# Layer-normalised linear attention followed by a top-2 mixture-of-experts feed-forward block

A Trainium2 kernel in raw Bass, and a series of changes to it. Each change is traced through the code, then its result is given.

The kernel works in two phases on one core, with a separate instruction stream for each engine and semaphores between them. In the first phase `run_groups` walks NG groups of four 128-token tiles as a software pipeline: each slot normalises and projects group `ga` while it finishes attention, residual, second normalisation, top-2 routing and row scatter for group `gb`, with `xn`, `qk`, `row` and `slot` double-buffered. The vector engine then builds tables that map each of NS row blocks to an expert and to a place in `xs`. In the second phase `run_slots` loads each block into one of eight `xt` buffers, transposes it, runs the two expert matmuls with a Gelu between them, and scatters `y` into `ys`; the matmul outputs alternate between two PSUM banks. Last, the vector engine adds the two gated expert rows to `x2`, and the sync queue stores the result.

## The inputs

The reference program's inputs, by name, type and shape:

~~~text
L0_attn_x: float32 [16, 256, 128]
L0_attn_Wq: float32 [128, 128]
L0_attn_bq: float32 [128]
L0_attn_Wk: float32 [128, 128]
L0_attn_bk: float32 [128]
L0_attn_Wv: float32 [128, 128]
L0_attn_bv: float32 [128]
L0_attn_Wo: float32 [128, 128]
L0_attn_bo: float32 [128]
L0_attn_m: float32 [16]
L0_ffn_Wg: float32 [8, 128]
L0_ffn_w1: float32 [8, 128, 512]
L0_ffn_b1: float32 [8, 512]
L0_ffn_w2: float32 [8, 512, 128]
L0_ffn_b2: float32 [8, 128]
~~~

## The kernel

This version passes the check below.

~~~python
from contextlib import ExitStack
import numpy as np
import concourse.bass as bass
from concourse import mybir
P = 128
F32 = mybir.dt.float32
BF16 = mybir.dt.bfloat16
I32 = mybir.dt.int32
ALU = mybir.AluOpType
ACT = mybir.ActivationFunctionType
AX = mybir.AxisListType.X
LN_EPS = 1e-5
L2_EPS = 1e-12
def moe_block(nc, x, Wq, bq, Wk, bk, Wv, bv, Wo, bo, m, Wg, w1, b1, w2, b2, out, xs, ys):
    NB, S, D = x.shape
    HEADS = m.shape[0]
    HD = D // HEADS
    E, _, F = w1.shape
    FC = F // P
    K = 2
    T = NB * S
    NT = T // P
    G = 4
    NG = NT // G
    BG = G * P // S
    TB = S // P
    REGION = T + P
    ROW = D + 1
    NS = K * NT + E
    U = 8
    SENT_OUT = K * T
    assert D == P and NS % U == 0 and NG % 2 == 0 and NG >= 4 and E == NG
    x_v = x.rearrange("b (u p) f -> p (b u) f", p=P)
    out_v = out.rearrange("b (u p) f -> p (b u) f", p=P)
    ys_v = ys.rearrange("(k t p) f -> p k t f", k=K, p=P)
    with ExitStack() as ctx:
        def sb(name, shape, dt=F32):
            return ctx.enter_context(nc.sbuf_tensor(name, shape, dt))
        def pb(name, shape, dt=F32):
            return ctx.enter_context(nc.psum_tensor(name, shape, dt))
        def sem(name):
            return ctx.enter_context(nc.semaphore(name))
        xin = sb("xin", [P, NT, D])
        x2 = sb("x2", [P, NT, D])
        w1s = sb("w1s", [P, E, F])
        w2s = sb("w2s", [P, E, FC, D])
        b2bc = sb("b2bc", [P, E, D])
        bobc = sb("bobc", [P, D])
        wqk = sb("wqk", [P, 2 * D])
        wv = sb("wv", [P, D])
        wo = sb("wo", [P, D])
        wgrow = sb("wgrow", [E, D])
        wgT = sb("wgT", [P, E])
        brow = sb("brow", [1, 3 * D])
        b1row = sb("b1row", [1, E, F])
        mcol = sb("mcol", [P, 1])
        ident = sb("ident", [P, P])
        headmask = sb("headmask", [P, P])
        negmean = sb("negmean", [P, P])
        onerow = sb("onerow", [1, P])
        tri = sb("tri", [P, P], BF16)
        ones = sb("ones", [P, P], BF16)
        eps = sb("eps", [P, 1])
        rev = sb("rev", [P, G, E])
        revi = sb("revi", [P, G, E], I32)
        regbase = sb("regbase", [P, G, E])
        regbasei = sb("regbasei", [P, G, E], I32)
        dest = sb("dest", [P, NT, K], I32)
        sidx = sb("sidx", [1, NS])
        sidxi = sb("sidxi", [1, NS], I32)
        padrow = sb("padrow", [P, ROW])
        stats = sb("stats", [P, G, 6])
        sv = sb("sv", [P, G, 2])
        md = sb("md", [P, G])
        var = sb("var", [P, G])
        std = sb("std", [P, G])
        rstd = sb("rstd", [P, G])
        mms = sb("mms", [P, G])
        xn = sb("xn", [P, 2, G, D])
        xnT = sb("xnT", [P, G, P])
        sq = sb("sq", [P, G * 2 * HEADS, HD])
        n2 = sb("n2", [P, G * 2 * HEADS])
        nrm = sb("nrm", [P, G * 2 * HEADS])
        rn = sb("rn", [P, G * 2 * HEADS])
        qk = sb("qk", [P, 2, G, 2 * D])
        qT = sb("qT", [P, G, P])
        xk = sb("xk", [P, BG * D])
        mt = sb("mt", [P, BG * D])
        gm = sb("gm", [P, BG * D])
        stats2 = sb("stats2", [P, G, 6])
        sv2 = sb("sv2", [P, G, 2])
        md2 = sb("md2", [P, G])
        var2 = sb("var2", [P, G])
        std2 = sb("std2", [P, G])
        rstd2 = sb("rstd2", [P, G])
        mms2 = sb("mms2", [P, G])
        row = sb("row", [P, 2, G, K, ROW])
        x2T = sb("x2T", [P, G, P])
        logit = sb("logit", [P, NT, E])
        top = sb("top", [P, K, NT])
        eq = sb("eq", [P, G, E])
        key = sb("key", [P, G, E])
        kmax = sb("kmax", [P, G])
        sel = sb("sel", [P, G, K, E])
        rest = sb("rest", [P, G, E])
        mask = sb("mask", [P, G, E], BF16)
        msum = sb("msum", [P, E])
        seen = sb("seen", [P, E], BF16)
        pos = sb("pos", [P, G, E])
        spos = sb("spos", [P, G, K, E])
        slot = sb("slot", [P, 2, G, K], I32)
        cnt = sb("cnt", [1, E])
        cnti = sb("cnti", [1, E], I32)
        tilesi = sb("tilesi", [1, E], I32)
        tiles = sb("tiles", [1, E])
        tend = sb("tend", [1, E])
        tinc = sb("tinc", [1, E])
        past = sb("past", [1, NS, E])
        pinc = sb("pinc", [1, NS, E])
        esum = sb("esum", [1, NS])
        rsum = sb("rsum", [1, NS])
        etab = sb("etab", [1, NS], I32)
        rtab = sb("rtab", [1, NS], I32)
        ptab = sb("ptab", [1, E], I32)
        onee = sb("onee", [1, E])
        scratch = sb("scratch", [1, 2])
        dlog = sb("dlog", [P, NT, E])
        elog = sb("elog", [P, NT, E])
        dtop = sb("dtop", [P, NT])
        etop = sb("etop", [P, NT])
        esm = sb("esm", [P, NT])
        gate = sb("gate", [P, K, NT])
        xt = sb("xt", [P, U, ROW])
        xT = sb("xT", [P, 2, P])
        h = sb("h", [P, 2, F])
        hT = sb("hT", [P, 2, FC, P])
        y = sb("y", [P, U, D])
        yback = sb("yback", [P, 2, K, G, D])
        psX = pb("psX", [P, 512])
        psQK = pb("psQK", [P, 1024])
        psQ = pb("psQ", [P, 512])
        psKV = pb("psKV", [P, 512])
        psG = pb("psG", [P, 512])
        psO = pb("psO", [P, 512])
        psW = pb("psW", [P, 512])
        psXK, psMT = psKV[:, 0:BG * D], psKV[:, BG * D:2 * BG * D]
        psGM = psG[:, 0:BG * D]
        psL = psG[:, 256:256 + G * E].rearrange("p (g e) -> p g e", g=G)
        psPos = psG[:, 320:320 + G * E].rearrange("p (g e) -> p g e", g=G)
        psCnt = psG[0:1, 384:384 + E]
        psXT = [psX[:, 0:P], psW[:, 0:P]]
        psH = [psQK[:, 0:F], psQK[:, 512:512 + F]]
        psHT = [psQ, psKV]
        psY = [psO[:, 0:D], psG[:, 0:D]]
        s_xin = [sem(f"s_xin{i}") for i in range(3)]
        s_wa = sem("s_wa")
        s_wb = sem("s_wb")
        s_w2 = sem("s_w2")
        s_zero = sem("s_zero")
        s_const = sem("s_const")
        s_iota = sem("s_iota")
        s_cf = sem("s_cf")
        s_ea = sem("s_ea")
        s_eb = sem("s_eb")
        s_hm = sem("s_hm")
        s_pw = sem("s_pw")
        s_w = sem("s_w")
        s_wg = sem("s_wg")
        s_bo = sem("s_bo")
        s_st = sem("s_st")
        s_hf = sem("s_hf")
        s_hf2 = sem("s_hf2")
        s_mv = sem("s_mv")
        s_std = sem("s_std")
        s_rstd = sem("s_rstd")
        s_xn = sem("s_xn")
        s_psX = sem("s_psX")
        s_xnT = sem("s_xnT")
        s_psQK = sem("s_psQK")
        s_sq = sem("s_sq")
        s_n2r = sem("s_n2r")
        s_n2 = sem("s_n2")
        s_nrm = sem("s_nrm")
        s_rn = sem("s_rn")
        s_qk = sem("s_qk")
        s_psQ = sem("s_psQ")
        s_psXK = sem("s_psXK")
        s_qT = sem("s_qT")
        s_xk = sem("s_xk")
        s_psMT = sem("s_psMT")
        s_mt = sem("s_mt")
        s_psGM = sem("s_psGM")
        s_gm = sem("s_gm")
        s_psO = sem("s_psO")
        s_x2 = sem("s_x2")
        s_st2 = sem("s_st2")
        s_mv2 = sem("s_mv2")
        s_std2 = sem("s_std2")
        s_rstd2 = sem("s_rstd2")
        s_row = sem("s_row")
        s_psR = sem("s_psR")
        s_x2T = sem("s_x2T")
        s_psW = sem("s_psW")
        s_w1 = sem("s_w1")
        s_psL = sem("s_psL")
        s_xb = sem("s_xb")
        s_rt = sem("s_rt")
        s_sp = sem("s_sp")
        s_carry = sem("s_carry")
        s_mask = sem("s_mask")
        s_psPos = sem("s_psPos")
        s_seen = sem("s_seen")
        s_pos = sem("s_pos")
        s_slot = sem("s_slot")
        s_scat = [sem(f"s_scat{i}") for i in range(2)]
        s_cnt = sem("s_cnt")
        s_tb = sem("s_tb")
        s_tab = sem("s_tab")
        s_pad = sem("s_pad")
        s_dlog = sem("s_dlog")
        s_elog = sem("s_elog")
        s_gt = sem("s_gt")
        s_gate = sem("s_gate")
        s_xt = [sem(f"s_xt{i}") for i in range(U)]
        s_psXT = sem("s_psXT")
        s_xT = sem("s_xT")
        s_psH = sem("s_psH")
        s_h = sem("s_h")
        s_psHT = sem("s_psHT")
        s_hT = sem("s_hT")
        s_psY = sem("s_psY")
        s_y = sem("s_y")
        s_back = [sem(f"s_back{i}") for i in range(U)]
        s_yb = [sem(f"s_yb{i}") for i in range(2)]
        s_o1 = sem("s_o1")
        s_o = sem("s_o")
        s_out = sem("s_out")
        block = ctx.enter_context(nc.Block())
        def after(eng, s, v):
            if not isinstance(v, int) or v > 0:
                eng.wait_ge(s, v)
        def run_groups(eng, slot_of):
            slot_of(0, None, None, None)
            slot_of(1, 0, 0, 0)
            slot_of(2, 1, 1, 0)
            with eng.Fori(1, NG // 2 - 1) as i:
                slot_of(i * 2 + 1, i * 2, 0, i)
                slot_of(i * 2 + 2, i * 2 + 1, 1, i)
            slot_of(NG - 1, NG - 2, 0, NG // 2 - 1)
            slot_of(None, NG - 1, 1, NG // 2 - 1)
        def run_slots(eng, one):
            for b in range(U):
                one(b, b, 0)
            with eng.Fori(1, NS // U - 1) as i:
                for b in range(U):
                    one(i * U + b, b, i)
            for b in range(U):
                one(NS - U + b, b, NS // U - 1)
        def tiles_of(t, g):
            return t[:, bass.ds(g * G, G)]
        @block.sync
        def _(sp):
            sp.dma_start(xin[:, 0:G, :], x_v[:, 0:G, :]).then_inc(s_xin[0], 16)
            sp.dma_start(wqk[:, 0:D], Wq).then_inc(s_wa, 16)
            sp.dma_start(wqk[:, D:2 * D], Wk).then_inc(s_wa, 16)
            sp.dma_start(wv[:], Wv).then_inc(s_wa, 16)
            sp.dma_start(wo[:], Wo).then_inc(s_wa, 16)
            sp.dma_start(wgrow[:], Wg).then_inc(s_wa, 16)
            sp.dma_start(xin[:, G:2 * G, :], x_v[:, G:2 * G, :]).then_inc(s_xin[1], 16)
            sp.dma_start(xin[:, 2 * G:NT, :], x_v[:, 2 * G:NT, :]).then_inc(s_xin[2], 16)
            sp.dma_start(b1row[:], b1.rearrange("e f -> (e f)").rearrange("(a e f) -> a e f", a=1, e=E)).then_inc(s_wb, 16)
            sp.dma_start(w1s[:], w1.rearrange("e d f -> d e f")).then_inc(s_wb, 16)
            sp.dma_start(w2s[:], w2.rearrange("e (c p) d -> p e c d", p=P)).then_inc(s_w2, 16)
            sp.dma_start(b2bc[:], b2.partition_broadcast(P)).then_inc(s_w2, 16)
            sp.wait_ge(s_zero, 2)
            sp.dma_start(xs[E * REGION:E * REGION + P, :], padrow[:]).then_inc(s_pad, 16)
            sp.wait_ge(s_tab, 1)
            with sp.Fori(0, E) as e:
                r = sp.value_load(ptab[0:1, bass.ds(e, 1)], min_val=0, max_val=E * REGION - P)
                sp.dma_start(xs[bass.ds(r, P), :], padrow[:]).then_inc(s_pad, 16)
            sp.wait_ge(s_pad, 16 * (E + 1))
            for p in range(2):
                sp.wait_ge(s_scat[p], 16 * G * K * NG // 2)
            def load(s, b, i):
                after(sp, s_back[b], 16 * i)
                r = sp.value_load(rtab[0:1, bass.ds(s, 1)], min_val=0, max_val=E * REGION)
                sp.dma_start(xt[:, b, :], xs[bass.ds(r, P), :]).then_inc(s_xt[b], 16)
            run_slots(sp, load)
            for b in range(U):
                sp.wait_ge(s_back[b], 16 * (NS // U))
            for c in range(2):
                for k in range(K):
                    sp.dma_start(yback[:, c, k], ys_v[:, k, c * G:(c + 1) * G, :]).then_inc(s_yb[c], 16)
            def give(c, p, more):
                sp.wait_ge(s_o, c + 1)
                sp.dma_start(out_v[:, bass.ds(c * G, G), :], tiles_of(x2, c)).then_inc(s_out, 16)
                if more:
                    for k in range(K):
                        sp.dma_start(yback[:, p, k], ys_v[:, k, bass.ds(c * G + 2 * G, G), :]).then_inc(s_yb[p], 16)
            with sp.Fori(0, NG // 2 - 1) as i:
                give(i * 2, 0, True)
                give(i * 2 + 1, 1, True)
            give(NG - 2, 0, False)
            give(NG - 1, 1, False)
            sp.wait_ge(s_out, 16 * NG)
        @block.gpsimd
        def _(pool):
            pool.memset(ident[:], 0.0)
            pool.memset(headmask[:], 1.0)
            pool.memset(tri[:], 1.0)
            pool.memset(padrow[:], 0.0)
            pool.memset(ones[:], 1.0)
            pool.memset(negmean[:], -1.0 / D)
            pool.memset(onerow[:], 1.0 / D)
            pool.memset(eps[:], LN_EPS)
            pool.memset(onee[:], 1.0)
            pool.memset(scratch[:], 0.0)
            pool.memset(seen[:], 0.0).then_inc(s_zero, 1)
            pool.wait_ge(s_zero, 1)
            pool.affine_select(out=ident[:], in_=ident[:], compare_op=ALU.not_equal, fill=1.0, base=0,
                               pattern=[[-1, P]], channel_multiplier=1)
            pool.affine_select(out=tri[:], in_=tri[:], compare_op=ALU.is_ge, fill=0.0, base=-1,
                               pattern=[[1, P]], channel_multiplier=-1)
            hm = headmask[:].rearrange("p (h d) -> p h d", h=HEADS)
            pool.affine_select(out=hm, in_=hm, compare_op=ALU.is_ge, fill=0.0, base=0,
                               pattern=[[-HD, HEADS], [0, HD]], channel_multiplier=1).then_inc(s_const, 1)
            pool.wait_ge(s_const, 1)
            pool.affine_select(out=hm, in_=hm, compare_op=ALU.is_ge, fill=0.0, base=HD - 1,
                               pattern=[[HD, HEADS], [0, HD]], channel_multiplier=-1).then_inc(s_const, 1)
            pool.iota(padrow[:, D:ROW].bitcast(I32), pattern=[[0, 1]], base=SENT_OUT,
                      channel_multiplier=0).then_inc(s_zero, 1)
            pool.iota(revi[:], pattern=[[0, G], [-1, E]], base=E, channel_multiplier=0)
            pool.iota(regbasei[:], pattern=[[0, G], [REGION, E]], base=0, channel_multiplier=0)
            pool.iota(dest[:], pattern=[[P, NT], [T, K]], base=0, channel_multiplier=1)
            pool.iota(sidxi[:], pattern=[[1, NS]], base=0, channel_multiplier=0).then_inc(s_iota, 1)
            xs_bound = pool.to_reg(E * REGION - 1)
            ys_bound = pool.to_reg(K * T - 1)
            def carry_wait(n):
                after(pool, s_carry, n)
                pool.tensor_tensor(scratch[0:1, 1:2], scratch[0:1, 0:1], scratch[0:1, 0:1], ALU.add).then_inc(s_carry, 1)
            def slot_of(ga, gb, p, i):
                if ga is not None:
                    for c in range(3):
                        if isinstance(ga, int) and ga == c:
                            pool.wait_ge(s_xin[c], 16)
                    if not isinstance(ga, int):
                        pool.wait_ge(s_xin[2], 16)
                    if isinstance(ga, int) and ga == 0:
                        pool.wait_ge(s_bo, 16)
                    pool.tensor_tensor(tiles_of(x2, ga), tiles_of(xin, ga),
                                       bobc[:].unsqueeze(1).to_broadcast([P, G, D]), ALU.add).then_inc(s_xb, 1)
                if gb is not None:
                    pool.wait_ge(s_slot, gb + 1)
                    carry_wait(gb)
                    for j in range(G):
                        for k in range(K):
                            pool.indirect_dma_start(
                                out=xs, out_offset=bass.IndirectOffsetOnAxis(ap=slot[:, p, j, k:k + 1], axis=0),
                                in_=row[:, p, j, k, :], in_offset=None,
                                bounds_check=xs_bound, oob_is_err=False).then_inc(s_scat[p], 16)
            run_groups(pool, slot_of)
            def put(s, b, i):
                pool.wait_ge(s_y, s + 1)
                carry_wait(s + NG)
                pool.indirect_dma_start(
                    out=ys, out_offset=bass.IndirectOffsetOnAxis(ap=xt[:, b, D:ROW].bitcast(I32), axis=0),
                    in_=y[:, b, :], in_offset=None,
                    bounds_check=ys_bound, oob_is_err=False).then_inc(s_back[b], 16)
            run_slots(pool, put)
        @block.tensor
        def _(pe):
            def centred(dst, src, bias):
                mm = pe.matmul(dst, negmean[:], src, start=True, stop=bias is None)
                if bias is not None:
                    mm = pe.matmul(dst, onerow[:], bias, start=False, stop=True)
                return mm
            pe.wait_ge(s_zero, 2)
            pe.wait_ge(s_const, 2)
            pe.wait_ge(s_wa, 16 * 5)
            pe.wait_ge(s_ea, 16 * 3)
            pe.transpose(psW[:, 0:E], wgrow[:], ident[0:E, 0:E]).then_inc(s_pw, 1)
            centred(psQK[:, 0:2 * D], wqk[:], brow[0:1, 0:2 * D])
            centred(psO[:, 0:D], wv[:], brow[0:1, 2 * D:3 * D]).then_inc(s_pw, 1)
            pe.wait_ge(s_wg, 1)
            centred(psG[:, 0:E], wgT[:], None).then_inc(s_pw, 1)
            def slot_of(ga, gb, p, i):
                pa = 0 if gb is None else 1 - p if ga is not None else None
                if gb is not None:
                    pe.wait_ge(s_qk, gb + 1)
                    after(pe, s_x2T, gb)
                    for j in range(G):
                        mm = pe.transpose(psQ[:, j * P:(j + 1) * P], qk[:, p, j, 0:D], ident[:])
                    mm.then_inc(s_psQ, 1)
                    after(pe, s_mt, gb)
                    for b in range(BG):
                        for u in range(TB):
                            mm = pe.matmul(psXK[:, b * D:(b + 1) * D], xn[:, p, b * TB + u, :],
                                           qk[:, p, b * TB + u, D:2 * D], start=u == 0, stop=u == TB - 1)
                    mm.then_inc(s_psXK, 1)
                    pe.wait_ge(s_xk, gb + 1)
                    if isinstance(gb, int) and gb == 0:
                        pe.wait_ge(s_w, 2)
                    pe.matmul(psMT, wv[:], xk[:], start=True, stop=True).then_inc(s_psMT, 1)
                if ga is not None:
                    pe.wait_ge(s_xn, ga + 1)
                    after(pe, s_xnT, ga)
                    for j in range(G):
                        mm = pe.transpose(psX[:, j * P:(j + 1) * P], xn[:, pa, j, :], ident[:])
                    mm.then_inc(s_psX, 1)
                if gb is not None:
                    pe.wait_ge(s_mt, gb + 1)
                    after(pe, s_pos, gb)
                    for b in range(BG):
                        mm = pe.matmul(psGM[:, b * D:(b + 1) * D], mt[:, b * D:(b + 1) * D], wo[:],
                                       start=True, stop=True)
                    mm.then_inc(s_psGM, 1)
                if ga is not None:
                    pe.wait_ge(s_xnT, ga + 1)
                    if isinstance(ga, int) and ga == 0:
                        pe.wait_ge(s_w, 2)
                    after(pe, s_qk, ga)
                    for j in range(G):
                        mm = pe.matmul(psQK[:, j * 2 * D:(j + 1) * 2 * D], xnT[:, j, :], wqk[:], start=True, stop=True)
                    mm.then_inc(s_psQK, 1)
                if gb is not None:
                    pe.wait_ge(s_qT, gb + 1)
                    pe.wait_ge(s_gm, gb + 1)
                    after(pe, s_x2, gb)
                    for j in range(G):
                        mm = pe.matmul(psO[:, j * D:(j + 1) * D], qT[:, j, :], gm[:, j // TB * D:(j // TB + 1) * D],
                                       start=True, stop=True)
                    mm.then_inc(s_psO, 1)
                    if isinstance(gb, int) and gb == 0:
                        pe.wait_ge(s_wb, 32)
                        pe.wait_ge(s_w, 3)
                    after(pe, s_w1, gb)
                    centred(psW[:], w1s[:, bass.ds(gb, 1), :], b1row[0:1, bass.ds(gb, 1), :]).then_inc(s_psW, 1)
                    pe.wait_ge(s_row, gb + 1)
                    for j in range(G):
                        mm = pe.transpose(psQ[:, j * P:(j + 1) * P], row[:, p, j, 0, 0:D], ident[:])
                    mm.then_inc(s_psR, 1)
                    pe.wait_ge(s_x2T, gb + 1)
                    for j in range(G):
                        mm = pe.matmul(psL[:, j, :], x2T[:, j, :], wgT[:], start=True, stop=True)
                    mm.then_inc(s_psL, 1)
                    pe.wait_ge(s_mask, gb + 1)
                    pe.matmul(psPos, tri[:], mask[:], start=True, stop=False)
                    for j in range(G - 1):
                        pe.matmul(psPos[:, j + 1:G, :], ones[:], mask[:, j:j + 1, :].to_broadcast([P, G - 1 - j, E]),
                                  start=False, stop=False)
                    pe.matmul(psPos, ones[:], seen[:].unsqueeze(1).to_broadcast([P, G, E]),
                              start=False, stop=True).then_inc(s_psPos, 1)
            run_groups(pe, slot_of)
            pe.wait_ge(s_seen, NG)
            pe.matmul(psCnt, ones[:, 0:1], seen[:], start=True, stop=True).then_inc(s_cnt, 1)
            pe.wait_ge(s_tab, 1)
            pe.wait_ge(s_w1, E)
            pe.wait_ge(s_w2, 32)
            def expert(s):
                return pe.value_load(etab[0:1, bass.ds(s, 1)], min_val=0, max_val=E - 1)
            def turn_in(s, b, i):
                q = b % 2
                pe.wait_ge(s_xt[b], (i + 1) * 16)
                after(pe, s_xT, s - 1)
                pe.transpose(psXT[q], xt[:, b, 0:D], ident[:]).then_inc(s_psXT, 1)
            def up(s, b):
                q = b % 2
                e = expert(s)
                pe.wait_ge(s_xT, s + 1)
                after(pe, s_h, s - 1)
                pe.matmul(psH[q], xT[:, q, :], w1s[:, bass.ds(e, 1), :], start=True, stop=True).then_inc(s_psH, 1)
            def turn_h(s, b):
                q = b % 2
                pe.wait_ge(s_h, s + 1)
                after(pe, s_hT, s - 1)
                for c in range(FC):
                    mm = pe.transpose(psHT[q][:, c * P:(c + 1) * P], h[:, q, c * P:(c + 1) * P], ident[:])
                mm.then_inc(s_psHT, 1)
            def down(s, b):
                q = b % 2
                e = expert(s)
                pe.wait_ge(s_hT, s + 1)
                after(pe, s_y, s - 1)
                for c in range(FC):
                    mm = pe.matmul(psY[q], hT[:, q, c, :], w2s[:, bass.ds(e, 1), c, :],
                                   start=c == 0, stop=c == FC - 1)
                mm.then_inc(s_psY, 1)
            turn_in(0, 0, 0)
            turn_in(1, 1, 0)
            up(0, 0)
            def one(s, b, i):
                last = isinstance(s, int)
                if not (last and s + 2 >= NS):
                    turn_in(s + 2, (b + 2) % U, i + (b + 2) // U)
                if not (last and s + 1 >= NS):
                    up(s + 1, (b + 1) % U)
                turn_h(s, b)
                if not (last and s == 0):
                    down(s - 1, (b - 1) % U)
            run_slots(pe, one)
            down(NS - 1, U - 1)
        @block.scalar
        def _(act):
            act.dma_start(brow[0:1, 0:D], bq.rearrange("(a f) -> a f", a=1)).then_inc(s_ea, 16)
            act.dma_start(brow[0:1, D:2 * D], bk.rearrange("(a f) -> a f", a=1)).then_inc(s_ea, 16)
            act.dma_start(brow[0:1, 2 * D:3 * D], bv.rearrange("(a f) -> a f", a=1)).then_inc(s_ea, 16)
            act.dma_start(bobc[:], bo.partition_broadcast(P)).then_inc(s_bo, 16)
            act.dma_start(mcol[:], m.rearrange("(h a) -> h a", a=1).to_broadcast([HEADS, HD])).then_inc(s_hm, 16)
            act.wait_ge(s_hm, 16)
            act.activation(mcol[:], mcol[:], ACT.Exp, scale=-1.0).then_inc(s_eb, 1)
            act.wait_ge(s_eb, 3)
            act.activation(mcol[:], mcol[:], ACT.Exp, scale=-float(np.log(S))).then_inc(s_eb, 1)
            def slot_of(ga, gb, p, i):
                if ga is not None:
                    act.wait_ge(s_mv, ga + 1)
                    act.activation(std[:], var[:], ACT.Sqrt, bias=eps[:, 0:1], scale=1.0 / D).then_inc(s_std, 1)
                if gb is not None:
                    act.wait_ge(s_psQ, gb + 1)
                    act.copy(qT[:], psQ[:].rearrange("p (g t) -> p g t", g=G)).then_inc(s_qT, 1)
                if ga is not None:
                    act.wait_ge(s_psX, ga + 1)
                    act.copy(xnT[:], psX[:].rearrange("p (g t) -> p g t", g=G)).then_inc(s_xnT, 1)
                if gb is not None:
                    act.wait_ge(s_psGM, gb + 1)
                    act.copy(gm[:], psGM).then_inc(s_gm, 1)
                if ga is not None:
                    act.wait_ge(s_psQK, ga + 1)
                    after(act, s_n2, ga)
                    act.activation(sq[:].rearrange("p a d -> p (a d)"), psQK[:], ACT.Square).then_inc(s_sq, 1)
                if gb is not None:
                    act.wait_ge(s_mv2, gb + 1)
                    act.activation(std2[:], var2[:], ACT.Sqrt, bias=eps[:, 0:1], scale=1.0 / D).then_inc(s_std2, 1)
                if ga is not None:
                    act.wait_ge(s_n2, ga + 1)
                    act.activation(nrm[:], n2[:], ACT.Sqrt).then_inc(s_nrm, 1)
                if gb is not None:
                    act.wait_ge(s_psR, gb + 1)
                    act.copy(x2T[:], psQ[:].rearrange("p (g t) -> p g t", g=G)).then_inc(s_x2T, 1)
            run_groups(act, slot_of)
            act.wait_ge(s_dlog, 1)
            act.activation(elog[:], dlog[:], ACT.Exp)
            act.activation(etop[:], dtop[:], ACT.Exp).then_inc(s_elog, 1)
            def xin_T(s, b):
                act.wait_ge(s_psXT, s + 1)
                after(act, s_psH, s - 1)
                act.copy(xT[:, b % 2, :], psXT[b % 2]).then_inc(s_xT, 1)
            def one(s, b, i):
                if not (isinstance(s, int) and s + 1 >= NS):
                    xin_T(s + 1, b + 1)
                act.wait_ge(s_psH, s + 1)
                after(act, s_psHT, s - 1)
                act.activation(h[:, b % 2, :], psH[b % 2], ACT.Gelu).then_inc(s_h, 1)
            xin_T(0, 0)
            run_slots(act, one)
        @block.vector
        def _(dve):
            dve.wait_ge(s_iota, 1)
            dve.tensor_copy(rev[:], revi[:])
            dve.tensor_copy(regbase[:], regbasei[:])
            dve.tensor_copy(sidx[:], sidxi[:]).then_inc(s_cf, 1)
            def weights():
                dve.wait_ge(s_pw, 1)
                dve.tensor_copy(wgT[:], psW[:, 0:E]).then_inc(s_wg, 1)
                dve.wait_ge(s_pw, 2)
                dve.tensor_tensor(wqk[:], psQK[:, 0:2 * D], wqk[:], ALU.add).then_inc(s_w, 1)
                dve.tensor_tensor(wv[:], psO[:, 0:D], wv[:], ALU.add).then_inc(s_w, 1)
                dve.wait_ge(s_pw, 3)
                dve.tensor_tensor(wgT[:], psG[:, 0:E], wgT[:], ALU.add).then_inc(s_w, 1)
                dve.wait_ge(s_eb, 1)
                dve.tensor_scalar(mcol[:], mcol[:], 1.0, None, ALU.add).then_inc(s_eb, 1)
                dve.wait_ge(s_eb, 2)
                dve.reciprocal(mcol[:], mcol[:]).then_inc(s_eb, 1)
                dve.wait_ge(s_eb, 4)
                dve.wait_ge(s_const, 2)
                dve.tensor_scalar(headmask[:], headmask[:], mcol[:, 0:1], None, ALU.mult).then_inc(s_cf, 1)
            def halves(src, g, st, s_stats):
                for j in range(G):
                    b = dve.bn_stats(st[:, j, :], tiles_of(src, g)[:, j, :])
                b.then_inc(s_stats, 1)
            def moments(st, sv, md, var, s_stats, s_half, s_done, n):
                dve.wait_ge(s_stats, n)
                dve.tensor_tensor(sv[:], st[:, :, 1:3], st[:, :, 4:6], ALU.add)
                dve.tensor_tensor(md[:], st[:, :, 1], st[:, :, 4], ALU.subtract).then_inc(s_half, 1)
                dve.wait_ge(s_half, 2 * n - 1)
                dve.tensor_tensor(md[:], md[:], md[:], ALU.mult).then_inc(s_half, 1)
                dve.wait_ge(s_half, 2 * n)
                dve.scalar_tensor_tensor(out=var[:], in0=md[:], scalar=D / 4.0, in1=sv[:, :, 1],
                                         op0=ALU.mult, op1=ALU.add).then_inc(s_done, 1)
            def centre(mms, rstd, sv, std, s_done):
                dve.reciprocal(rstd[:], std[:])
                dve.scalar_tensor_tensor(out=mms[:], in0=sv[:, :, 0], scalar=0.5, in1=std[:],
                                         op0=ALU.mult, op1=ALU.subtract).then_inc(s_done, 1)
            def first_argmax(values, gb, k, waits):
                r0 = waits
                best = top[:, k, bass.ds(gb * G, G)]
                dve.tensor_reduce(best, values, AX, ALU.max).then_inc(s_rt, 1)
                dve.wait_ge(s_rt, r0 + 1)
                dve.tensor_tensor(eq[:], values, best.unsqueeze(2).to_broadcast([P, G, E]),
                                  ALU.is_equal).then_inc(s_rt, 1)
                dve.wait_ge(s_rt, r0 + 2)
                dve.tensor_tensor(key[:], eq[:], rev[:], ALU.mult).then_inc(s_rt, 1)
                dve.wait_ge(s_rt, r0 + 3)
                dve.tensor_reduce(kmax[:], key[:], AX, ALU.max).then_inc(s_rt, 1)
                dve.wait_ge(s_rt, r0 + 4)
                dve.tensor_tensor(sel[:, :, k, :], key[:], kmax[:].unsqueeze(2).to_broadcast([P, G, E]),
                                  ALU.is_equal).then_inc(s_rt, 1)
                dve.wait_ge(s_rt, r0 + 5)
            def slot_of(ga, gb, p, i):
                pa = 0 if gb is None else 1 - p if ga is not None else None
                if ga is not None:
                    if isinstance(ga, int):
                        dve.wait_ge(s_xin[min(ga, 2)], 16)
                    else:
                        dve.wait_ge(s_xin[2], 16)
                    halves(xin, ga, stats, s_st)
                    moments(stats, sv, md, var, s_st, s_hf, s_mv, ga + 1)
                if isinstance(ga, int) and ga == 0:
                    weights()
                if gb is not None:
                    dve.wait_ge(s_psXK, gb + 1)
                    dve.tensor_copy(xk[:], psXK).then_inc(s_xk, 1)
                if ga is not None:
                    dve.wait_ge(s_std, ga + 1)
                    centre(mms, rstd, sv, std, s_rstd)
                    dve.wait_ge(s_rstd, ga + 1)
                    for j in range(G):
                        b = dve.tensor_scalar(xn[:, pa, j, :], tiles_of(xin, ga)[:, j, :], mms[:, j:j + 1],
                                              rstd[:, j:j + 1], ALU.subtract, ALU.mult)
                    b.then_inc(s_xn, 1)
                if gb is not None:
                    dve.wait_ge(s_psMT, gb + 1)
                    if isinstance(gb, int) and gb == 0:
                        dve.wait_ge(s_cf, 2)
                    dve.tensor_tensor(mt[:].rearrange("p (b f) -> p b f", b=BG),
                                      psMT.rearrange("p (b f) -> p b f", b=BG),
                                      headmask[:].unsqueeze(1).to_broadcast([P, BG, D]), ALU.mult).then_inc(s_mt, 1)
                    dve.wait_ge(s_psO, gb + 1)
                    dve.wait_ge(s_xb, gb + 1)
                    dve.tensor_tensor(tiles_of(x2, gb), psO[:].rearrange("p (g f) -> p g f", g=G),
                                      tiles_of(x2, gb), ALU.add).then_inc(s_x2, 1)
                if ga is not None:
                    if gb is not None:
                        dve.wait_ge(s_x2, gb + 1)
                    dve.wait_ge(s_sq, ga + 1)
                    dve.tensor_reduce(n2[:], sq[:], AX, ALU.add).then_inc(s_n2r, 1)
                if gb is not None:
                    dve.wait_ge(s_x2, NG) if ga is None else None
                    halves(x2, gb, stats2, s_st2)
                    moments(stats2, sv2, md2, var2, s_st2, s_hf2, s_mv2, gb + 1)
                if ga is not None:
                    dve.wait_ge(s_n2r, ga + 1)
                    dve.tensor_scalar(n2[:], n2[:], L2_EPS * L2_EPS, None, ALU.max).then_inc(s_n2, 1)
                if gb is not None:
                    dve.wait_ge(s_std2, gb + 1)
                    centre(mms2, rstd2, sv2, std2, s_rstd2)
                    dve.wait_ge(s_rstd2, gb + 1)
                    after(dve, s_scat[p], i * 16 * G * K)
                    for j in range(G):
                        dve.tensor_scalar(row[:, p, j, :, 0:D],
                                          tiles_of(x2, gb)[:, j:j + 1, :].to_broadcast([P, K, D]),
                                          mms2[:, j:j + 1], rstd2[:, j:j + 1], ALU.subtract, ALU.mult)
                    dve.tensor_copy(row[:, p, :, :, D:ROW].bitcast(I32).rearrange("p g k a -> p g (k a)"),
                                    dest[:, bass.ds(gb * G, G), :]).then_inc(s_row, 1)
                if ga is not None:
                    dve.wait_ge(s_nrm, ga + 1)
                    dve.reciprocal(rn[:], nrm[:]).then_inc(s_rn, 1)
                    dve.wait_ge(s_rn, ga + 1)
                    dve.tensor_tensor(qk[:, pa].rearrange("p g (h d) -> p (g h) d", d=HD),
                                      psQK[:].rearrange("p (a d) -> p a d", d=HD),
                                      rn[:].unsqueeze(2).to_broadcast([P, G * 2 * HEADS, HD]), ALU.mult).then_inc(s_qk, 1)
                if gb is not None:
                    dve.wait_ge(s_psW, gb + 1)
                    w = w1s[:, bass.ds(gb, 1), :]
                    dve.tensor_tensor(w, psW[:].unsqueeze(1), w, ALU.add).then_inc(s_w1, 1)
                    dve.wait_ge(s_psL, gb + 1)
                    lg = tiles_of(logit, gb)
                    dve.tensor_copy(lg, psL).then_inc(s_rt, 1)
                    r = gb * 13
                    dve.wait_ge(s_rt, r + 1)
                    first_argmax(lg, gb, 0, r + 1)
                    dve.scalar_tensor_tensor(out=rest[:], in0=sel[:, :, 0, :], scalar=-3e38, in1=lg,
                                             op0=ALU.mult, op1=ALU.add).then_inc(s_rt, 1)
                    dve.wait_ge(s_rt, r + 7)
                    first_argmax(rest[:], gb, 1, r + 7)
                    after(dve, s_psPos, gb)
                    dve.tensor_tensor(mask[:], sel[:, :, 0, :], sel[:, :, 1, :], ALU.add).then_inc(s_mask, 1)
                    dve.wait_ge(s_mask, gb + 1)
                    dve.tensor_reduce(msum[:], mask[:].rearrange("p g e -> p e g"), AX, ALU.add).then_inc(s_rt, 1)
                    dve.wait_ge(s_psPos, gb + 1)
                    dve.tensor_tensor(pos[:], psPos, regbase[:], ALU.add).then_inc(s_pos, 1)
                    dve.wait_ge(s_rt, r + 13)
                    dve.tensor_tensor(seen[:], seen[:], msum[:], ALU.add).then_inc(s_seen, 1)
                    dve.wait_ge(s_pos, gb + 1)
                    for k in range(K):
                        b = dve.tensor_tensor(spos[:, :, k, :], sel[:, :, k, :], pos[:], ALU.mult)
                    b.then_inc(s_sp, 1)
                    dve.wait_ge(s_sp, gb + 1)
                    with nc.allow_low_precision(reason="row numbers below 2**24, summed in float32"):
                        dve.tensor_reduce(slot[:, p], spos[:], AX, ALU.add).then_inc(s_slot, 1)
            run_groups(dve, slot_of)
            n = 0
            def chain(ins):
                nonlocal n
                n += 1
                ins.then_inc(s_tb, 1)
                dve.wait_ge(s_tb, n)
            dve.wait_ge(s_cnt, 1)
            chain(dve.tensor_copy(cnt[:], psCnt))
            dve.tensor_tensor(ptab[:], cnt[:], regbase[0:1, 0, :], ALU.add)
            chain(dve.tensor_scalar(cnti[:], cnt[:], float(P - 1), None, ALU.add))
            chain(dve.tensor_scalar(tilesi[:], cnti[:], P.bit_length() - 1, None, ALU.logical_shift_right))
            chain(dve.tensor_copy(tiles[:], tilesi[:]))
            dve.tensor_tensor_scan(tend[:], onee[:], tiles[:], 0.0, ALU.mult, ALU.add)
            chain(dve.tensor_scalar(tinc[:], tiles[:], -float(P), float(REGION), ALU.mult, ALU.add))
            chain(dve.tensor_tensor(past[:], sidx[:].unsqueeze(2).to_broadcast([1, NS, E]),
                                    tend[:].unsqueeze(1).to_broadcast([1, NS, E]), ALU.is_ge))
            dve.tensor_reduce(esum[:], past[:], AX, ALU.add)
            chain(dve.tensor_tensor(pinc[:], past[:], tinc[:].unsqueeze(1).to_broadcast([1, NS, E]), ALU.mult))
            dve.tensor_scalar(etab[:], esum[:], float(E - 1), None, ALU.min)
            chain(dve.tensor_reduce(rsum[:], pinc[:], AX, ALU.add))
            chain(dve.scalar_tensor_tensor(out=rsum[:], in0=sidx[:], scalar=float(P), in1=rsum[:],
                                           op0=ALU.mult, op1=ALU.add))
            dve.tensor_scalar(rtab[:], rsum[:], float(E * REGION), None, ALU.min).then_inc(s_tab, 1)
            dve.tensor_tensor(dtop[:], top[:, 1, :], top[:, 0, :], ALU.subtract)
            dve.tensor_tensor(dlog[:], logit[:], top[:, 0, :].unsqueeze(2).to_broadcast([P, NT, E]),
                              ALU.subtract).then_inc(s_dlog, 1)
            dve.wait_ge(s_elog, 1)
            dve.tensor_reduce(esm[:], elog[:], AX, ALU.add).then_inc(s_gt, 1)
            dve.wait_ge(s_gt, 1)
            dve.reciprocal(gate[:, 0, :], esm[:]).then_inc(s_gt, 1)
            dve.wait_ge(s_gt, 2)
            dve.tensor_tensor(gate[:, 1, :], etop[:], gate[:, 0, :], ALU.mult).then_inc(s_gate, 1)
            def turned(s, b):
                dve.wait_ge(s_psHT, s + 1)
                after(dve, s_psY, s - 1)
                dve.tensor_copy(hT[:, b % 2], psHT[b % 2][:].rearrange("p (c t) -> p c t", c=FC)).then_inc(s_hT, 1)
            def result(s, b, i):
                e = dve.value_load(etab[0:1, bass.ds(s, 1)], min_val=0, max_val=E - 1)
                dve.wait_ge(s_psY, s + 1)
                after(dve, s_back[b], 16 * i)
                dve.tensor_tensor(y[:, b:b + 1, :], psY[b % 2].unsqueeze(1), b2bc[:, bass.ds(e, 1), :],
                                  ALU.add).then_inc(s_y, 1)
            def one(s, b, i):
                turned(s, b)
                if not (isinstance(s, int) and s == 0):
                    result(s - 1, (b - 1) % U, i if b else i - 1)
            dve.wait_ge(s_tab, 1)
            dve.wait_ge(s_w2, 32)
            run_slots(dve, one)
            result(NS - 1, U - 1, NS // U - 1)
            dve.wait_ge(s_gate, 1)
            def combine(c, p, i):
                dve.wait_ge(s_yb[p], (i + 1) * 16 * K)
                for k in range(K):
                    for j in range(G):
                        o = x2[:, bass.ds(c * G + j, 1), :]
                        b = dve.scalar_tensor_tensor(out=o, in0=yback[:, p, k, j:j + 1, :],
                                                     scalar=gate[:, k, bass.ds(c * G + j, 1)], in1=o,
                                                     op0=ALU.mult, op1=ALU.add)
                    b.then_inc([s_o1, s_o][k], 1)
                    if k == 0:
                        dve.wait_ge(s_o1, c + 1)
            with dve.Fori(0, NG // 2) as i:
                combine(i * 2, 0, i)
                combine(i * 2 + 1, 1, i)
NAMES = ["x", "Wq", "bq", "Wk", "bk", "Wv", "bv", "Wo", "bo", "m"]
FFN = ["Wg", "w1", "b1", "w2", "b2"]
def kernel(**inputs):
    import concourse.bacc as bacc
    from concourse.bass_utils import run_bass_kernel_spmd
    nc = bacc.Bacc("TRN2", target_bir_lowering=False, num_devices=1)
    arrays, args = {}, []
    for name in [f"L0_attn_{n}" for n in NAMES] + [f"L0_ffn_{n}" for n in FFN]:
        a = np.ascontiguousarray(inputs[name])
        arrays[f"in_{name}"] = a
        args.append(nc.dram_tensor(f"in_{name}", a.shape, mybir.dt.from_np(a.dtype), kind="ExternalInput").ap())
    nb, s, d = inputs["L0_attn_x"].shape
    e = inputs["L0_ffn_w1"].shape[0]
    args.append(nc.dram_tensor("out", (nb, s, d), F32, kind="ExternalOutput").ap())
    args.append(nc.dram_tensor("xs", (e * (nb * s + P) + P, d + 1), F32).ap())
    args.append(nc.dram_tensor("ys", (2 * nb * s, d), F32).ap())
    moe_block(nc, *args)
    r = run_bass_kernel_spmd(nc, [arrays], core_ids=[0])
    return r.results[0]["out"]
~~~

## The check

Each version is built for the chip and then run in the instruction-level simulator with its race detector on. The run must end, and the outputs must be finite and agree with the reference within bounds. A version can fail by a data race (a PSUM bank conflict among them), a semaphore race, a deadlock, NaN or inf, wrong values, a read of memory that it has not written, or a refusal by the build. The simulator fills memory that was never written with NaN and refuses most reads of bytes that still belong to an earlier tile.

## Change 1, to the kernel above

~~~diff
--- before.py
+++ after.py
@@ -242,11 +242,9 @@
         def run_groups(eng, slot_of):
             slot_of(0, None, None, None)
             slot_of(1, 0, 0, 0)
-            slot_of(2, 1, 1, 0)
-            with eng.Fori(1, NG // 2 - 1) as i:
+            with eng.Fori(1, NG // 2) as i:
+                slot_of(i * 2, i * 2 - 1, 1, i - 1)
                 slot_of(i * 2 + 1, i * 2, 0, i)
-                slot_of(i * 2 + 2, i * 2 + 1, 1, i)
-            slot_of(NG - 1, NG - 2, 0, NG // 2 - 1)
             slot_of(None, NG - 1, 1, NG // 2 - 1)
         def run_slots(eng, one):
             for b in range(U):
@@ -335,9 +333,8 @@
             pool.iota(sidxi[:], pattern=[[1, NS]], base=0, channel_multiplier=0).then_inc(s_iota, 1)
             xs_bound = pool.to_reg(E * REGION - 1)
             ys_bound = pool.to_reg(K * T - 1)
-            def carry_wait(n):
-                after(pool, s_carry, n)
-                pool.tensor_tensor(scratch[0:1, 1:2], scratch[0:1, 0:1], scratch[0:1, 0:1], ALU.add).then_inc(s_carry, 1)
+            turns = pool.alloc_register("turns")
+            pool.reg_mov(turns, 0)
             def slot_of(ga, gb, p, i):
                 if ga is not None:
                     for c in range(3):
@@ -351,7 +348,7 @@
                                        bobc[:].unsqueeze(1).to_broadcast([P, G, D]), ALU.add).then_inc(s_xb, 1)
                 if gb is not None:
                     pool.wait_ge(s_slot, gb + 1)
-                    carry_wait(gb)
+                    pool.reg_add(turns, turns, 1)
                     for j in range(G):
                         for k in range(K):
                             pool.indirect_dma_start(
@@ -361,7 +358,7 @@
             run_groups(pool, slot_of)
             def put(s, b, i):
                 pool.wait_ge(s_y, s + 1)
-                carry_wait(s + NG)
+                pool.reg_add(turns, turns, 1)
                 pool.indirect_dma_start(
                     out=ys, out_offset=bass.IndirectOffsetOnAxis(ap=xt[:, b, D:ROW].bitcast(I32), axis=0),
                     in_=y[:, b, :], in_offset=None,
~~~

The change folds the middle slots of `run_groups` into one loop and replaces the `s_carry` wait and `scratch` add with a count in register `turns`. Two things are to be checked: whether each indirect DMA reads `slot`, `row` and `y` only after the `s_slot` or `s_y` wait has held, and whether every folded slot receives the right group, buffer half and `s_scat` count.

On the Pool queue `pool.wait_ge(s_slot, gb + 1)` stands before the G * K = 8 indirect DMAs of a group, and `pool.wait_ge(s_y, s + 1)` before the one in `put`. Between wait and DMA there is now a `reg_add`, which touches no tensor. `s_slot` is raised by the reduce that writes `slot[:, p]`. Before that reduce the vector engine waits for `s_psL`, and the matmuls that raise `s_psL` come after `pe.wait_ge(s_row, gb + 1)`, so `row` is complete as well. `s_y` is raised by the add that writes `y`. Every source is therefore ready.

Trip i calls `slot_of(i * 2, i * 2 - 1, 1, i - 1)` and `slot_of(i * 2 + 1, i * 2, 0, i)` for i from 1 to NG/2 - 1. Thus `ga` takes 2 to NG - 1 and `gb` takes 1 to NG - 2, once each, `p` is the parity of `gb`, and the last argument is `gb // 2`. That many earlier groups used half `p`, each raising `s_scat[p]` by 8 * 16 = 128, which matches `i * 16 * G * K`. Since `ga` is at least 2, the wait on `s_xin[2]` is the right one.

Verdict: it passes the check.

Result: the version passed the check.

## Change 2, to the kernel above

~~~diff
--- before.py
+++ after.py
@@ -242,11 +242,9 @@
         def run_groups(eng, slot_of):
             slot_of(0, None, None, None)
             slot_of(1, 0, 0, 0)
-            slot_of(2, 1, 1, 0)
-            with eng.Fori(1, NG // 2 - 1) as i:
+            with eng.Fori(1, NG // 2) as i:
+                slot_of(i * 2, i * 2 - 1, 1, i - 1)
                 slot_of(i * 2 + 1, i * 2, 0, i)
-                slot_of(i * 2 + 2, i * 2 + 1, 1, i)
-            slot_of(NG - 1, NG - 2, 0, NG // 2 - 1)
             slot_of(None, NG - 1, 1, NG // 2 - 1)
         def run_slots(eng, one):
             for b in range(U):
@@ -314,7 +312,6 @@
             pool.memset(onerow[:], 1.0 / D)
             pool.memset(eps[:], LN_EPS)
             pool.memset(onee[:], 1.0)
-            pool.memset(scratch[:], 0.0)
             pool.memset(seen[:], 0.0).then_inc(s_zero, 1)
             pool.wait_ge(s_zero, 1)
             pool.affine_select(out=ident[:], in_=ident[:], compare_op=ALU.not_equal, fill=1.0, base=0,
~~~

The change folds the middle slots of `run_groups` into one loop and deletes the memset of `scratch`. Two things are to be checked: whether every folded slot receives the right group, buffer half and `s_scat` count, and whether `scratch[0:1, 0:1]` has been written before the add in `carry_wait` reads it.

The folded loop runs i from 1 to NG/2 - 1 and gives the pairs (2i, 2i - 1) and (2i + 1, 2i), so `gb` takes 1 to NG - 2 in order. An odd `gb` gets half 1 with count i - 1, an even one half 0 with count i. Both counts equal the number of earlier groups in that half, and each such group adds 8 DMAs of 16 to `s_scat[p]`. The fold is right.

`scratch` is `[1, 2]`. With the memset deleted, the line that uses it is the add in `carry_wait`, which takes `scratch[0:1, 0:1]` for both inputs and writes `scratch[0:1, 1:2]`. Column 0 is thus an input and column 1 the output. The Pool queue reaches the add first in `slot_of(1, 0, 0, 0)`, once `s_slot` is 1, and there it reads column 0 with no write before it.

The simulator refuses that read. A chip would not be harmed, because the sum lands in column 1 and feeds neither a later add nor a DMA.

Verdict: it reads memory that it has not written, or goes out of bounds.

Result: the version read memory that it had not written, or went out of bounds.

~~~text
RuntimeError: Attempt to read data for sbuf tensor scratch (id: 89) accessed memory that's uninitialized
~~~

## Change 3, to the kernel above

~~~diff
--- before.py
+++ after.py
@@ -391,7 +391,7 @@
                     for j in range(G):
                         mm = pe.transpose(psQ[:, j * P:(j + 1) * P], qk[:, p, j, 0:D], ident[:])
                     mm.then_inc(s_psQ, 1)
-                    after(pe, s_mt, gb)
+                    after(pe, s_xk, gb)
                     for b in range(BG):
                         for u in range(TB):
                             mm = pe.matmul(psXK[:, b * D:(b + 1) * D], xn[:, p, b * TB + u, :],
~~~

The change makes the tensor engine wait on `s_xk` instead of `s_mt` before the `psXK` matmuls. Two things are to be checked: whether the vector engine has finished reading the preceding group's `psMT` before those matmuls write bank `psKV`, and whether the preceding group's `psXK` has been copied to `xk` before it is overwritten.

Bank `psKV` holds `psXK` in its first BG * D columns and `psMT` in the next BG * D. The vector engine reads `psMT` of group gb - 1 in the multiply that writes `mt` and raises `s_mt` to gb. In the slot of group gb - 1 the tensor engine passes `pe.wait_ge(s_mt, gb + 1)` before its `psGM` matmuls, and with that slot's group number the value is gb. The `psXK` matmuls of group gb come after that wait in the tensor engine's own program. The multiply has therefore ended before they write the bank, although the line in front of them no longer names `s_mt`.

The copy `dve.tensor_copy(xk[:], psXK)` of group gb - 1 raises `s_xk` to gb. The new line `after(pe, s_xk, gb)` asks for exactly that count, so `psXK` has been drained before it is overwritten. The same count was also required before the `psMT` matmul of group gb - 1.

For group 0 both counts are 0: there is no preceding group, and no wait is needed.

Verdict: it passes the check.

Result: the version passed the check.

## Change 4, on top of change 1

~~~diff
--- before.py
+++ after.py
@@ -206,7 +206,6 @@
         s_xb = sem("s_xb")
         s_rt = sem("s_rt")
         s_sp = sem("s_sp")
-        s_carry = sem("s_carry")
         s_mask = sem("s_mask")
         s_psPos = sem("s_psPos")
         s_seen = sem("s_seen")
@@ -333,8 +332,8 @@
             pool.iota(sidxi[:], pattern=[[1, NS]], base=0, channel_multiplier=0).then_inc(s_iota, 1)
             xs_bound = pool.to_reg(E * REGION - 1)
             ys_bound = pool.to_reg(K * T - 1)
-            turns = pool.alloc_register("turns")
-            pool.reg_mov(turns, 0)
+            def carry_wait():
+                pool.tensor_tensor(scratch[0:1, 1:2], scratch[0:1, 0:1], scratch[0:1, 0:1], ALU.add)
             def slot_of(ga, gb, p, i):
                 if ga is not None:
                     for c in range(3):
@@ -348,7 +347,7 @@
                                        bobc[:].unsqueeze(1).to_broadcast([P, G, D]), ALU.add).then_inc(s_xb, 1)
                 if gb is not None:
                     pool.wait_ge(s_slot, gb + 1)
-                    pool.reg_add(turns, turns, 1)
+                    carry_wait()
                     for j in range(G):
                         for k in range(K):
                             pool.indirect_dma_start(
@@ -358,7 +357,7 @@
             run_groups(pool, slot_of)
             def put(s, b, i):
                 pool.wait_ge(s_y, s + 1)
-                pool.reg_add(turns, turns, 1)
+                carry_wait()
                 pool.indirect_dma_start(
                     out=ys, out_offset=bass.IndirectOffsetOnAxis(ap=xt[:, b, D:ROW].bitcast(I32), axis=0),
                     in_=y[:, b, :], in_offset=None,
~~~

The change drops `s_carry` and register `turns`, and makes `carry_wait` a plain add into `scratch` with no wait or increment. Two things are to be checked: whether successive adds that write `scratch[0:1, 1:2]` are ordered as the check requires, and whether each indirect DMA reads `slot`, `row` and `y` only after the `s_slot` or `s_y` wait has held.

`carry_wait` writes `scratch[0:1, 1:2]` once per group and once per `put`, with no semaphore raised. Take groups 0 and 1. In `slot_of(1, 0, 0, 0)` the Pool queue issues the `x2` add of group 1, which raises `s_xb` to 2, and after it the `scratch` add of group 0. The add of group 1 waits for `s_slot` at 2. On the way to that count the vector engine awaits `s_xb` at 2, raised before the first `scratch` add, and its `s_scat[1]` count for group 1 is 0 * 16 * G * K = 0. So the `s_slot` wait says nothing about the first `scratch` add, and the two writes to the same element are unordered.

The DMAs themselves are sound: `s_slot` or `s_y` is awaited before each is issued.

The Trainium skill's page "GPSIMD Engine Reference" says that an instruction's completion does not hold back the next Pool instruction, and between two compute instructions on the Pool queue the check does not count issue order as a fence. A chip would not be harmed: both adds store 0 + 0 in an element that feeds nothing. The check's rule is what is broken.

Verdict: it fails with a data race.

Result: the version failed with a data race.

~~~text
RaceCondition: Single-core race (core 0)
WRITE(scratch) without proper synchronization with prior op WRITE(scratch) which is Pool instruction #28, but this WRITE is only synchronized with Pool instructions through #27.
Prior Instruction I-622 :  PL TensorTensor wait:S[s_slot]>=1 out=[dt.float32@scratch_set+1:[[2, 1], [1, 1]]] in=[dt.float32@scratch_set:[[2, 1], [1, 1]], dt.float32@scratch_set:[[2, 1], [1, 1]]] op=AluOpType.add 
Current Instruction I-651 :  PL TensorTensor wait:S[s_slot]>=R[Pool_tmp_638] out=[dt.float32@scratch_set+1:[[2, 1], [1, 1]]] in=[dt.float32@scratch_set:[[2, 1], [1, 1]], dt.float32@scratch_set:[[2, 1], [1, 1]]] op=AluOpType.add 
~~~

## Change 5, to the kernel above

~~~diff
--- before.py
+++ after.py
@@ -409,7 +409,7 @@
                     mm.then_inc(s_psX, 1)
                 if gb is not None:
                     pe.wait_ge(s_mt, gb + 1)
-                    after(pe, s_pos, gb)
+                    after(pe, s_gm, gb)
                     for b in range(BG):
                         mm = pe.matmul(psGM[:, b * D:(b + 1) * D], mt[:, b * D:(b + 1) * D], wo[:],
                                        start=True, stop=True)
@@ -440,6 +440,7 @@
                         mm = pe.transpose(psQ[:, j * P:(j + 1) * P], row[:, p, j, 0, 0:D], ident[:])
                     mm.then_inc(s_psR, 1)
                     pe.wait_ge(s_x2T, gb + 1)
+                    after(pe, s_mask, gb)
                     for j in range(G):
                         mm = pe.matmul(psL[:, j, :], x2T[:, j, :], wgT[:], start=True, stop=True)
                     mm.then_inc(s_psL, 1)
~~~

The change makes the `psGM` matmuls wait on `s_gm` instead of `s_pos`, and adds a wait on `s_mask` before the `psL` matmuls. Two things are to be checked: whether the preceding group's read of `psPos` into `pos` has ended before `psGM` is written in bank `psG`, and whether the `s_mask` count can be reached without the `psL` matmuls it holds back.

Bank `psG` holds `psGM`, `psL` and `psPos`. For group gb - 1 the vector engine reads `psPos` in the add that writes `pos` and raises `s_pos` to gb, and it then waits for that count itself, with `dve.wait_ge(s_pos, gb + 1)`, before it forms `spos`. Its multiply into `mt` for group gb belongs to the next slot, behind that wait, and raises `s_mt` to gb + 1. The tensor engine's `pe.wait_ge(s_mt, gb + 1)` stands before the `psGM` matmuls of group gb. It therefore carries `s_pos` at gb, and the read of `psPos` has ended. The new `after(pe, s_gm, gb)` covers the scalar engine's read of the preceding `psGM`.

`s_mask` rises by one per group, in the add that writes `mask`. The new line asks for gb, the total of groups 0 to gb - 1. The `psL` matmuls held back belong to group gb, whose mask would be number gb + 1. In the preceding slot the tensor engine already required the count gb before its `psPos` matmuls, so the new wait is met on arrival and closes no circle.

Verdict: it passes the check.

Result: the version passed the check.

## Change 6, to the kernel above

~~~diff
--- before.py
+++ after.py
@@ -242,11 +242,9 @@
         def run_groups(eng, slot_of):
             slot_of(0, None, None, None)
             slot_of(1, 0, 0, 0)
-            slot_of(2, 1, 1, 0)
-            with eng.Fori(1, NG // 2 - 1) as i:
+            with eng.Fori(1, NG // 2) as i:
+                slot_of(i * 2, i * 2 - 1, 1, i - 1)
                 slot_of(i * 2 + 1, i * 2, 0, i)
-                slot_of(i * 2 + 2, i * 2 + 1, 1, i)
-            slot_of(NG - 1, NG - 2, 0, NG // 2 - 1)
             slot_of(None, NG - 1, 1, NG // 2 - 1)
         def run_slots(eng, one):
             for b in range(U):
@@ -391,7 +389,7 @@
                     for j in range(G):
                         mm = pe.transpose(psQ[:, j * P:(j + 1) * P], qk[:, p, j, 0:D], ident[:])
                     mm.then_inc(s_psQ, 1)
-                    after(pe, s_mt, gb)
+                    after(pe, s_xk, gb)
                     for b in range(BG):
                         for u in range(TB):
                             mm = pe.matmul(psXK[:, b * D:(b + 1) * D], xn[:, p, b * TB + u, :],
@@ -400,6 +398,7 @@
                     pe.wait_ge(s_xk, gb + 1)
                     if isinstance(gb, int) and gb == 0:
                         pe.wait_ge(s_w, 2)
+                    after(pe, s_mt, gb)
                     pe.matmul(psMT, wv[:], xk[:], start=True, stop=True).then_inc(s_psMT, 1)
                 if ga is not None:
                     pe.wait_ge(s_xn, ga + 1)
~~~

The change folds the middle slots of `run_groups` into one loop, puts `s_xk` before the `psXK` matmuls and moves the `s_mt` wait to the `psMT` matmul. Two things are to be checked: whether the preceding group's read of `psMT` has ended before `psXK` is written in bank `psKV`, and whether every folded slot receives the right group, buffer half and `s_scat` count.

In the slot of group gb - 1 the tensor engine passes `pe.wait_ge(s_mt, gb + 1)`, there the value gb, before that group's `psGM` matmuls. `s_mt` reaches gb when the vector engine's multiply has read `psMT` of group gb - 1. The `psXK` matmuls of group gb come later in the same program, so that read of bank `psKV` is over before they write. `after(pe, s_xk, gb)` adds that the preceding `psXK` has been copied. The moved `after(pe, s_mt, gb)` asks for the preceding group's count, so it does not depend on the `psMT` matmul behind it.

The loop has NG/2 - 1 trips of two slots, NG - 2 in all, which with the two before it and one after gives NG + 1. `gb` = 2i - 1 gets half 1 and count i - 1; `gb` = 2i gets half 0 and count i. With 8 DMAs of 16 per group, `i * 16 * G * K` is exactly what the earlier groups of that half have raised. At i = 1 the odd slot asks for 0, since half 1 is unused until then. On the Pool queue `carry_wait(gb)` asks `s_carry` for gb, one per earlier group.

Verdict: it passes the check.

Result: the version passed the check.

## Change 7, on top of change 5

~~~diff
--- before.py
+++ after.py
@@ -400,6 +400,7 @@
                     pe.wait_ge(s_xk, gb + 1)
                     if isinstance(gb, int) and gb == 0:
                         pe.wait_ge(s_w, 2)
+                    after(pe, s_mt, gb)
                     pe.matmul(psMT, wv[:], xk[:], start=True, stop=True).then_inc(s_psMT, 1)
                 if ga is not None:
                     pe.wait_ge(s_xn, ga + 1)
@@ -440,7 +441,6 @@
                         mm = pe.transpose(psQ[:, j * P:(j + 1) * P], row[:, p, j, 0, 0:D], ident[:])
                     mm.then_inc(s_psR, 1)
                     pe.wait_ge(s_x2T, gb + 1)
-                    after(pe, s_mask, gb)
                     for j in range(G):
                         mm = pe.matmul(psL[:, j, :], x2T[:, j, :], wgT[:], start=True, stop=True)
                     mm.then_inc(s_psL, 1)
~~~

The change adds a wait on `s_mt` before the `psMT` matmul and removes the wait on `s_mask` before the `psL` matmuls. Two things are to be checked: whether that `s_mt` count can be reached without the `psMT` matmul it holds back, and whether the preceding group's reads of `psL` and `psPos` have ended before the `psGM` and `psL` matmuls write bank `psG`.

`s_mt` rises once per group, in the multiply that reads `psMT`. The added `after(pe, s_mt, gb)` holds back the `psMT` matmul of group gb and asks for gb, which the multiply of group gb - 1 supplies from the preceding `psMT`. The same count is already required before this group's `psXK` matmuls, so the wait holds when it is reached. For group 0 it emits nothing.

For group gb - 1 the vector engine copies `psL` into `logit`, raising `s_rt`, and waits with `dve.wait_ge(s_rt, r + 1)`. It later reads `psPos` into `pos` and waits for `s_pos` at gb. Its multiply for group gb lies behind both waits and raises `s_mt` to gb + 1, and `pe.wait_ge(s_mt, gb + 1)` precedes the `psGM` matmuls. Both reads are over by then.

The `psL` matmuls follow in the tensor engine's program, behind `pe.wait_ge(s_gm, gb + 1)`, which also ends the scalar engine's read of this group's `psGM`. Bank `psG` has no reader left, so the removed `s_mask` wait protected nothing further.

Verdict: it passes the check.

Result: the version passed the check.
